# Graph attention layer followed by a top-2 mixture-of-experts layer

A Trainium2 kernel in raw Bass, and a series of changes to it. Each change is traced through the code, then its result is given.

The tokens form 16 groups of 512, and each engine runs its own program, most of them unrolled over steps `t`; a step holds up to five groups at different stages, from first norm to routing. For each routed group the sync engine copies normalised rows into `rows[q]`, the vector engine writes weights, ids and the slot numbers `slot_i[q]`, and gpsimd scatters eight sets of 128 rows into the DRAM tensor `slots`. Expert blocks of 512 rows are then loaded from `slots`, put through the expert's two matrices, weighted into `ys[b]`, and scattered by gpsimd into `moe_rows`. The two expert results of each token are read back and added to `x_all`, which goes out. All ordering between engines and DMAs is by explicit semaphores, with buffers alternating by group parity `q` or block number `b`.

## The inputs

The reference program's inputs, by name, type and shape:

~~~text
x: float32 [128, 64, 128]
adj: int32 [64, 64]
L0_gnn_W: float32 [128, 128]
L0_gnn_a: float32 [256, 1]
L0_ffn_Wg: float32 [8, 128]
L0_ffn_bg: float32 [8]
L0_ffn_W1: float32 [8, 512, 128]
L0_ffn_b1: float32 [8, 512]
L0_ffn_W2: float32 [8, 128, 512]
L0_ffn_b2: float32 [8, 128]
~~~

## The kernel

This version passes the check below. Parts that the changes do not touch are left out, as marked.

~~~python
import concourse.bass as bass
from concourse import mybir
from contextlib import ExitStack
F32 = mybir.dt.float32
F32R = mybir.dt.float32r
BF16 = mybir.dt.bfloat16
I32 = mybir.dt.int32
U32 = mybir.dt.uint32
ALU = mybir.AluOpType
ACT = mybir.ActivationFunctionType
AX = mybir.AxisListType.X
P = 128
NODES = 64
TOKENS = 128 * NODES
D = 128
H = 512
E = 8
SUB = 4
GROUP = SUB * P
GROUPS = TOKENS // GROUP
HC = H // P
WEIGHT, ID = D, D + 1
ROW = D + 2
CAP = TOKENS + GROUP
EPS = 1e-5
SLOPE = 0.2
AHEAD = 4
BATCHES = [slice(0, 1), slice(1, AHEAD)]
BATCH = AHEAD - 1
FULL = TOKENS // GROUP
BUFS = 4
QUADS = 7
POOL_SUMS = 4
PE_SUMS = 7
PE_FIRST = 4
WARM_START, WARM_FIRST = 10, 8
FILL_STEP, FILL_NORM = 3, 8
SURE = 4
SURE_BLOCKS = 2 * SURE
SURE_GROUPS = 11
MOST_BLOCKS = TOKENS * 2 // GROUP + 2 * E
STAGES = 5
MASKED = -1e30
META = 4
LEAD = 2
FIRST = 1
HIGH, LOW = 14, 15
C_IDENT = 0
C_BEFORE = C_IDENT + P
C_EXPERT = C_BEFORE + P
C_BASE = C_EXPERT + 2 * SUB * E
C_TOKEN = C_BASE + SUB * E
C_PAD = C_TOKEN + 2 * SUB
C_FULL = C_PAD + SUB
C_END = C_FULL + FULL
def shape_constants(np):
# ... lines 57 to 59 left out
    c[:, C_EXPERT:C_BASE] = np.tile(np.arange(E), 2 * SUB)
    c[:, C_BASE:C_TOKEN] = np.tile(np.arange(E) * CAP, SUB)
# ... lines 62 to 67 left out
def gnn_moe_kernel(nc, x, adj, w, wt, a, wg_t, bg, w1_t, b1_t, w2_t, b2_t, consts, out):
    ctx = ExitStack()
    with ctx:
        def sb(name, shape, dt=F32):
            return ctx.enter_context(nc.sbuf_tensor(name, shape, dt))
        def sem(name):
            return ctx.enter_context(nc.semaphore(name))
        slots = nc.dram_tensor("expert_slots", [E * CAP + LEAD * GROUP, ROW], F32, kind="Internal").ap()
        moe_rows = nc.dram_tensor("moe_rows", [2 * TOKENS + 2 * GROUP, D], F32, kind="Internal").ap()
# ... lines 77 to 179 left out
        def moe_in(k, g):
            free = E if k == 0 else E - 1
            home = ((w1_raw, w2_raw), (w1_hi, w1_lo, w2_hi))[k][g // free][:, g % free]
            return home.bitcast(F32) if len(home.shape) == 2 else home.bitcast(F32).rearrange("p c d -> p (c d)")
        bank = [ctx.enter_context(nc.psum_tensor(f"bank{n}", [P, 512], F32)) for n in range(8)]
# ... lines 185 to 295 left out
        yt_ps = sem("yt_ps")
        ys_ok = sem("ys_ok")
        stood = sem("stood")
        sum_ok = sem("sum_ok")
        pe_sum_ok = sem("pe_sum_ok")
        final_ok = sem("final_ok")
        out_ok = sem("out_ok")
        due_met = sem("due_met")
        moe_got, moe_got1 = ([sem(f"{n}{g}") for g in range(GROUPS)] for n in ("moe_got", "moe_got1_"))
        x_in = [sem(f"x_in{q}") for q in range(2)]
        rows_out = [[sem(f"rows_out{q}_{half}") for half in range(2)] for q in range(2)]
        scattered = [sem(f"scattered{b}") for b in range(BUFS)]
        def rows_sent(eng, q, n):
            for half in range(2):
                eng.wait_ge(rows_out[q][half], 16 * SUB * n)
        def tiles(ap):
            return ap[:, :].rearrange("p (t j) -> p t j", t=SUB)
        def later(n):
            return not isinstance(n, int) or n > 0
        def norms(gx):
            return 2 if not isinstance(gx, int) or gx + AHEAD < GROUPS else 1
        pe_groups = range(PE_FIRST, PE_FIRST + PE_SUMS)
        sum_banks = [bank[n] for n in range(8) if n != 5]
        def by_steps(eng, step, end=GROUPS + STAGES - 1):
            def at(t):
                step(t, [t - n if 0 <= t - n < GROUPS else None for n in range(STAGES)], t % 2, t // 2)
            for t in range(end):
                at(t)
        def block_bound(eng, e):
            return eng.value_load(until_i[0:1, e:e + 1], min_val=SURE_BLOCKS + 1, max_val=MOST_BLOCKS)
        def pairs_and_rest(eng):
            eng.wait_ge(pairs_ok, 1)
            return [eng.value_load(until_i[0:1, E + n:E + n + 1], min_val=1, max_val=most) for n, most in ((0, 2 * E), (1, 2))]
        def all_sent(eng, pairs, rest):
            for b in range(2):
                eng.wait_ge(scattered[b], pairs * (16 * SUB) + 16 * SUB * QUADS)
            eng.wait_ge(scattered[2], rest * (16 * SUB) + 16 * SUB * QUADS)
            eng.wait_ge(scattered[3], 16 * SUB * (QUADS + 1))
        def load_block(eng, first_row, i):
            eng.wait_ge(xs_ps, i + FIRST)
            eng.wait_ge(meta_ok, i + FIRST)
            eng.dma_start(xs[:, :, :], slots[bass.ds(first_row, GROUP), :].rearrange("(p s) r -> p s r", s=SUB)
                          ).then_inc(xs_in, 16)
        def sure_row(i):
            return i // 2 * CAP + i % 2 * GROUP
        def rest_row(e):
            return e * CAP + (2 * GROUP if e < SURE else 0)
        block = ctx.enter_context(nc.Block())
        @block.sync
        def _(sp):
            sp.dma_start(a_sb[:, :], a).then_inc(c_a, 16)
            sp.dma_start(cst[:, :], consts).then_inc(c_cst, 16)
            sp.dma_start(x_all[:, 0, :, :], x_groups[0]).then_inc(x_in[0], 16)
            sp.dma_start(wt_sb[:, :], wt).then_inc(c_wt, 16)
            sp.wait_ge(int_zeros, 1)
            sp.dma_start(adj_i[0:NODES, 0:NODES], adj).then_inc(c_adj0, 16)
            sp.dma_start(adj_i[NODES:P, NODES:P], adj).then_inc(c_adj1, 16)
            sp.dma_start(w_sb[:, :], w).then_inc(c_w, 16)
            sp.dma_start(x_all[:, 1, :, :], x_groups[1]).then_inc(x_in[1], 16)
            sp.dma_start(wg_sb[:, :], wg_t).then_inc(c_wg, 16)
            sp.dma_start(bg_sb[:, :], bg.partition_broadcast(P)).then_inc(c_bg, 16)
            with sp.Fori(1, GROUPS // 2) as m:
                for q in range(2):
                    sp.wait_ge(x_in[q], 16 * m)
                    sp.dma_start(x_all[:, bass.ds(2 * m + q, 1), :, :],
                                 x_groups[bass.ds(2 * m + q, 1)].rearrange("g p s d -> p g s d")).then_inc(x_in[q], 16)
            sp.dma_start(w1_raw[:, :, :], w1_t).then_inc(c_w1, 16)
            sp.dma_start(w2_raw[:, :, :, :], w2_t).then_inc(c_w2, 16)
            sp.dma_start(b1_sb[:, :, :], b1_t).then_inc(c_b1, 16)
            sp.dma_start(b2_sb[:, :], b2_t).then_inc(c_b2, 16)
            def pass_on(m, q):
                g = 2 * m + q
                xn2_due, sent, passed = [v if isinstance(v, int) else nc.snap(v) for v in
                                         (SUB * g + SUB, 16 * SUB * m, 32 * g)]
                sp.wait_ge(xn2_ok, xn2_due)
                if later(m):
                    for half in range(2):
                        sp.wait_ge(rows_out[q][half], sent)
                if later(g):
                    sp.wait_ge(rowx_ok, passed)
                for k in range(2):
                    sp.dma_start(rows[q][:, k, :, 0:D], xn2[q][:, :, :]).then_inc(rowx_ok, 16)
            for q in range(2):
                pass_on(0, q)
            with sp.Fori(1, SURE_GROUPS // 2 + 1) as m:
                for q in range(2):
                    pass_on(m, q)
            pass_on(SURE_GROUPS // 2 + 1, 0)
            load_block(sp, sure_row(0), 0)
            pass_on(SURE_GROUPS // 2 + 1, 1)
            for q in range(2):
                pass_on(GROUPS // 2 - 1, q)
            sp.wait_ge(table_ok, 1)
            bounds = [SURE_BLOCKS]
            for q in range(2):
                rows_sent(sp, q, GROUPS // 2)
            n = sp.value_load(count_i[0:1, E - 1:E], min_val=0, max_val=TOKENS)
            for k in range(LEAD):
                sp.dma_start(slots[bass.ds(n + ((E - 1) * CAP + (k + 1) * GROUP), GROUP), :].rearrange("(p s) r -> p s r", s=SUB),
                             pad_rows[:, (E - 1) % 2, :, :]).then_inc(beyond_out, 16)
            for e in range(E - 1):
                bounds.append(block_bound(sp, e))
                sp.wait_ge(pads_out, 16 * max(e + 1, 2))
                with sp.Fori(bounds[e], bounds[e + 1]) as i:
                    row = nc.s_assert_within((i - bounds[e]) * GROUP + rest_row(e), rest_row(e), (e + 1) * CAP - GROUP,
                                             skip_runtime_bounds_check_because="an expert has at most TOKENS tokens")
# ... lines 402 to 406 left out
            def read_plane(k, g):
                sp.dma_start(moe_in(k, g), moe_groups[k, g]).then_inc((moe_got, moe_got1)[k][g], 16)
# ... lines 409 to 418 left out
        @block.gpsimd
        def _(pool):
            nc.gpsimd.memset(adj_i[:, :], 0).then_inc(int_zeros, 1)
            nc.gpsimd.memset(pad_rows[:, :, :, :], 0.0).then_inc(row_zeros, 1)
            pool.wait_ge(c_cst, 16)
            pool.wait_ge(row_zeros, 1)
            nc.gpsimd.tensor_copy(pad_rows[:, 0, :, ID].bitcast(I32), cst[:, C_PAD:C_FULL]).then_inc(pads_ok, 1)
            nc.gpsimd.tensor_scalar(pad_rows[:, 1, :, ID].bitcast(I32), cst[:, C_PAD:C_FULL], float(GROUP), None, ALU.add).then_inc(pads_ok, 1)
            pool.wait_ge(pads_ok, 2)
            for q in range(2):
                pool.wait_ge(x_in[q], 16 * (GROUPS // 2))
            for i in range(SURE_BLOCKS):
                nc.gpsimd.dma_start(slots[sure_row(i):sure_row(i) + GROUP, :].rearrange("(p s) r -> p s r", s=SUB),
                                    pad_rows[:, i // 2 % 2, :, :]).then_inc(sure_out, 16)
            pool.wait_ge(sure_out, 16 * SURE_BLOCKS)
            def step(t, groups, q, m):
                gr = groups[4]
                if gr is not None:
                    pool.wait_ge(slot_ok, gr + 1)
                    pool.wait_ge(rowx_ok, 32 * (gr + 1))
                    pool.sem_inc(stood, 1)
                    for k in range(2):
                        for j in range(SUB):
                            if k * SUB + j > 1:
                                pool.wait_ge(rows_out[q][j % 2], 16 * (SUB * (gr // 2) + k * (SUB // 2) + j // 2))
                            nc.gpsimd.indirect_dma_start(
                                out=slots, out_offset=bass.IndirectOffsetOnAxis(
                                    ap=slot_i[q][:, k * SUB + j:k * SUB + j + 1], axis=0),
                                in_=rows[q][:, k, j, :], in_offset=None).then_inc(rows_out[q][j % 2], 16)
            by_steps(pool, step)
            pairs, rest = pairs_and_rest(pool)
            def send_rows(i, b, landings=()):
                pool.wait_ge(ys_ok, i + (FIRST + 2))
                pool.sem_inc(stood, 1)
                for t in range(SUB):
                    if t == SUB // 2 and landings:
                        for of, sent in landings:
                            pool.wait_ge(scattered[of], sent * (16 * SUB))
                        pool.sem_inc(landed, 1)
                    nc.gpsimd.indirect_dma_start(
                        out=moe_rows, out_offset=bass.IndirectOffsetOnAxis(ap=ysi[b][:, t:t + 1], axis=0),
                        in_=ys[b][:, t, :], in_offset=None).then_inc(scattered[b], 16)
            def pool_sum(g):
                pool.wait_ge(moe_got[g], 16)
                x2 = x_all[:, g, :, :].rearrange("p s d -> p (s d)")
                nc.gpsimd.tensor_tensor(x2, x2, moe_in(0, g), ALU.add).then_inc(pool_sum_ok, 1)
            with pool.Fori(0, QUADS) as m:
                for b in range(BUFS):
                    send_rows(BUFS * m + b, b)
            for b in range(BUFS - 1):
                pool.wait_ge(scattered[b], QUADS * (16 * SUB))
            pool.sem_inc(landed, BUFS * QUADS - 1)
            with pool.Fori(0, pairs) as n:
                send_rows(2 * n + BUFS * QUADS, 0, ((3, QUADS), (1, n + QUADS)))
                send_rows(2 * n + (BUFS * QUADS + 1), 1, ((0, n + (QUADS + 1)),))
            with pool.Fori(0, rest) as r:
                send_rows(2 * pairs + r + BUFS * QUADS, 2, ((1, pairs + QUADS), (2, r + QUADS)))
            send_rows(2 * pairs + rest + BUFS * QUADS, 3)
            pool.wait_ge(scattered[2], (rest + QUADS) * (16 * SUB))
            pool.sem_inc(landed, 1)
            pool_sum(GROUPS - POOL_SUMS)
            pool.wait_ge(scattered[3], (QUADS + 1) * (16 * SUB))
            pool.sem_inc(landed, 1)
            for g in range(GROUPS - POOL_SUMS + 1, GROUPS):
                pool_sum(g)
        @block.scalar
        def _(act):
# ... lines 486 to 488 left out
            def high_halves(e):
                act.wait_ge(c_w1, 16)
                act.wait_ge(c_w2, 16)
                nc.scalar.copy(w1_hi[:, bass.ds(e, 1), :].rearrange("p e h -> p (e h)"),
                               w1_raw[:, bass.ds(e, 1), :].rearrange("p e h -> p (e h)"))
                nc.scalar.copy(w2_hi[:, bass.ds(e, 1), :, :].rearrange("p e c d -> p (e c d)"),
                               w2_raw[:, bass.ds(e, 1), :, :].rearrange("p e c d -> p (e c d)")).then_inc(hi_ok, 1)
            act.wait_ge(wa_ps, 1)
            nc.scalar.copy(w_a[:, :, :], ps_setup[:, 0:2 * P].rearrange("p (k j) -> p k j", k=2)).then_inc(wa_ok, 1)
# ... lines 498 to 505 left out
            def gap_exp(gl):
                act.wait_ge(gap_ok, gl + 1)
                nc.scalar.activation(gap_e[:, :], gap[:, :], ACT.Exp).then_inc(gape_ok, 1)
# ... lines 509 to 515 left out
            def turned_prob(g1):
                act.wait_ge(prob_ps, g1 + 1)
                if later(g1):
                    act.wait_ge(av_ps, g1)
                nc.scalar.copy(prob_t[:, :, :], tiles(ps_tp)).then_inc(prob_t_ok, 1)
            def second_root(gx):
                act.wait_ge(var2_ok, gx + 1)
                n = norms(gx)
                nc.scalar.activation(log2_v[:, 0:n, :], var2[:, 0:n, :], ACT.Ln).then_inc(log2_ok, 1)
                act.wait_ge(log2_ok, gx + 1)
                nc.scalar.activation(root2[:, 0:n, :], log2_v[:, 0:n, :], ACT.Exp, scale=-0.5).then_inc(root2_ok, 1)
# ... lines 527 to 534 left out
            def elu_exp(g1):
                for j in range(SUB):
                    last = nc.scalar.activation(hexp[:, j, :], tiles(ps_av)[:, j, :], ACT.Exp, scale=inv_sum[:, j:j + 1])
                last.then_inc(hexp_ok, 1)
            def second_norm(gx, q):
                act.wait_ge(shift_ok, gx + 1)
                if later(gx - 1):
                    act.wait_ge(rowx_ok, 32 * (gx - 1))
                for j in range(SUB):
                    nc.scalar.activation(xn2[q][:, j, :], x_all[:, bass.ds(gx, 1), j, :].rearrange("p g d -> p (g d)"), ACT.Identity, bias=shift[:, j:j + 1],
                                         scale=rstds[:, bass.ds(gx, 1), 0, j]).then_inc(xn2_ok, 1)
            def turned_norm(gx):
                act.wait_ge(xn2_ps, gx + 1)
                if later(gx):
                    act.wait_ge(gate_ps, gx)
                nc.scalar.copy(xn2_t[:, :], ps_t3[:, :]).then_inc(xn2_t_ok, 1)
# ... lines 551 to 586 left out
            def round_x(i):
                act.wait_ge(xs_ps, i + FIRST + 1)
                nc.scalar.copy(xh[:, :], ps_x[:, :]).then_inc(xh_ok, 1)
# ... lines 590 to 596 left out
            def result(i, e):
                act.wait_ge(y_ps, i + 1)
                nc.scalar.activation(yb[:, :], ps_y[:, :], ACT.Identity, bias=b2_sb[:, e:e + 1]
                                     ).then_inc(yb_ok, 1)
            def drain():
                last = GROUPS - 1
                softmax_exp(last)
                turned_prob(last)
                second_root(last - 1)
                gap_exp(last - 2)
                elu_relu(last)
                round_x(0)
                elu_exp(last)
                second_norm(last - 1, 0)
                rows_sent(act, 0, SURE_GROUPS // 2 + 1)
                rows_sent(act, 1, SURE_GROUPS // 2)
                load_block(act, sure_row(1), 1)
                act.wait_ge(c_b1, 16)
                act.wait_ge(c_b2, 16)
                hidden(0, 0, 0)
                turned_norm(last - 1)
                hidden(0, 0, 1)
                second_root(last)
                hidden(0, 0, 2)
                gap_exp(last - 1)
                hidden(0, 0, 3)
                round_x(1)
                load_block(act, sure_row(2), 2)
                second_norm(last, 1)
                turned_norm(last)
                result(0, 0)
                hidden(1, 0, 0)
                hidden(1, 0, 1)
                gap_exp(last)
                hidden(1, 0, 2)
                hidden(1, 0, 3)
                round_x(2)
                load_block(act, sure_row(3), 3)
                result(1, 0)
            def pad(e):
                n = act.value_load(count_i[0:1, e:e + 1], min_val=0, max_val=TOKENS)
                act.dma_start(slots[bass.ds(n + e * CAP, GROUP), :].rearrange("(p s) r -> p s r", s=SUB),
                              pad_rows[:, e % 2, :, :]).then_inc(pads_out, 16)
            by_steps(act, step, GROUPS)
# ... lines 641 to 670 left out
            for g in range(GROUPS):
                act.wait_ge(final_ok, g + 1)
                act.dma_start(out_groups[g], x_all[:, g, :, :]).then_inc(out_ok, 16)
            act.wait_ge(out_ok, 16 * GROUPS)
        @block.vector
        def _(dve):
# ... lines 677 to 694 left out
                last = nc.vector.tensor_scalar(a_rep[:, k, :], ones_b[:, :], a_sb[:, k:k + 1], None, ALU.mult)
            last.then_inc(a_rep_ok, 1)
            dve.wait_ge(c_adj0, 16)
            dve.wait_ge(c_adj1, 16)
            for t in range(SUB):
                last = nc.vector.tensor_scalar(mask_b[:, t, :], adj_i[:, :], 0, MASKED, ALU.is_le, ALU.mult)
            last.then_inc(mask_ok, 1)
            def first_stats(b):
                for g in range(BATCHES[b].start, BATCHES[b].stop):
                    dve.wait_ge(x_in[g % 2], 16 * (g // 2 + 1))
                    for j in range(SUB):
                        last = nc.vector.bn_stats(bn1[:, g - BATCHES[b].start, j, :], x_all[:, g, j, :])
                last.then_inc(stats1_ok, 1)
                dve.wait_ge(stats1_ok, b + 1)
                for g in range(BATCHES[b].start, BATCHES[b].stop):
                    for j in range(SUB):
                        last = nc.vector.bn_aggr(mv1[:, g, j, :], bn1[:, g - BATCHES[b].start, j, :])
                last.then_inc(aggr1_ok, 1)
                dve.wait_ge(aggr1_ok, b + 1)
                nc.vector.tensor_scalar(var1[:, BATCHES[b], :], mv1[:, BATCHES[b], :, 1], EPS, None, ALU.add).then_inc(var1_ok, 1)
            def first_rstd(b):
                n = BATCHES[b].stop - BATCHES[b].start
# ... lines 717 to 721 left out
                dve.wait_ge(square1_ok, 2 * b + 2)
                nc.vector.scalar_tensor_tensor(rstd1[:, BATCHES[b], :], square[:, 0:n, :], 1.5, root[:, 0:n, :], ALU.add, ALU.mult
                                               ).then_inc(rstd1_ok, 1)
            def add_counts(gr):
                of_floor = isinstance(gr, int) and gr == SURE_GROUPS - 1
                dve.wait_ge(rank_ps, gr + 1)
                dve.wait_ge(base_ok, gr + 1)
                nc.vector.tensor_tensor(rank[:, :, :], ps_rank.rearrange("p (t e) -> p t e", t=SUB),
                                        base[:, :, :], ALU.add).then_inc(rank_ok, 1)
                nc.vector.tensor_tensor(count_f[:, bass.ds(gr + 1, 1), :].rearrange("p g e -> p (g e)"), ps_count,
                                        count_f[:, bass.ds(gr, 1), :].rearrange("p g e -> p (g e)"), ALU.add
                                        ).then_inc(floor_ok if of_floor else count_ok, 1)
                if of_floor:
                    dve.wait_ge(floor_ok, 1)
                    nc.vector.tensor_tensor(count_f[:, SURE_GROUPS, :], count_f[:, SURE_GROUPS, :], floor[:, :], ALU.max
                                            ).then_inc(count_ok, 1)
            def add_bases(gr):
                dve.wait_ge(rank_ok, gr + 1)
                nc.vector.tensor_tensor(slot_p[:, :, :, :], chosen[:, :, :, :],
                                        rank[:, None, :, :].to_broadcast([P, 2, SUB, E]), ALU.mult
                                        ).then_inc(slotp_ok, 1)
                dve.wait_ge(count_ok, gr + 1)
                nc.vector.tensor_tensor(base[:, :, :], count_f[:, bass.ds(gr + 1, 1), :].to_broadcast([P, SUB, E]),
                                        cst[:, C_BASE:C_TOKEN].rearrange("p (t e) -> p t e", t=SUB), ALU.add
                                        ).then_inc(base_ok, 1)
            def write_slots(gr, q, m):
                dve.wait_ge(slotp_ok, gr + 1)
                if later(m - 2):
                    rows_sent(dve, q, m - 2)
                with nc.allow_low_precision(reason="one term of a sum is a slot's number, the others are zero"):
                    nc.vector.tensor_reduce(slot_i[q][:, :], slot_p[:, :, :, :].rearrange("p k t e -> p (k t) e"),
                                            AX, ALU.add).then_inc(slot_ok, 1)
            def elu_sum(gx):
                dve.wait_ge(hrelu_ok, gx + 1)
                dve.wait_ge(hexp_ok, gx + 1)
                nc.vector.scalar_tensor_tensor(u[:, :, :], hrelu[:, :, :], 1.0, hexp[:, :, :], ALU.add, ALU.min
                                               ).then_inc(u_ok, 1)
            def residual(gx):
                dve.wait_ge(u_ok, gx + 1)
                nc.vector.scalar_tensor_tensor(x_all[:, bass.ds(gx, 1), :, :].rearrange("p g s d -> p (g s) d"),
                                               u[:, :, :], -1.0,
                                               x_all[:, bass.ds(gx, 1), :, :].rearrange("p g s d -> p (g s) d"),
                                               ALU.add, ALU.add).then_inc(x2_ok, 1)
            def second_stats(gx):
                dve.wait_ge(x2_ok, gx + 1)
                dve.sem_inc(met, 1)
                for j in range(SUB):
                    last = nc.vector.bn_stats(bn2[:, j, :], x_all[:, bass.ds(gx, 1), j, :].rearrange("p g d -> p (g d)"))
                last.then_inc(stats2_ok, 1)
            def next_tokens(gl):
                if later(gl):
                    dve.wait_ge(rowid_ok, gl)
                    dve.wait_ge(token_ok, gl)
                nc.vector.tensor_scalar(token_f[:, :, :], token_f[:, :, :], float(GROUP), None, ALU.add).then_inc(token_ok, 1)
            def second_var(gx):
                dve.wait_ge(stats2_ok, gx + 1)
# ... lines 778 to 792 left out
            def choose(gl):
# ... lines 794 to 797 left out
                nc.vector.tensor_tensor(logit[:, :, :], gate.rearrange("p (t e) -> p t e", t=SUB),
                                        bg_sb[:, None, :].to_broadcast([P, SUB, E]), ALU.add).then_inc(logit_ok, 1)
                dve.wait_ge(logit_ok, gl + 1)
                dve.sem_inc(met, 1)
# ... lines 802 to 818 left out
            def choose_both(gl):
                dve.wait_ge(chosen_ok, gl + 1)
                if later(gl):
                    dve.wait_ge(rank_ps, gl)
                nc.vector.tensor_tensor(chosen_b[:, :, :], chosen[:, 0, :, :], chosen[:, 1, :, :], ALU.add
                                        ).then_inc(chosenb_ok, 1)
            def newton_1(gx):
                dve.wait_ge(root2_ok, gx + 1)
                n = norms(gx)
                nc.vector.tensor_tensor(square2[:, 0:n, :], root2[:, 0:n, :], root2[:, 0:n, :], ALU.mult).then_inc(square2_ok, 1)
            def newton_2(gx):
                n = norms(gx)
                dve.wait_ge(square2_ok, 2 * gx + 1)
                nc.vector.scalar_tensor_tensor(square2[:, 0:n, :], square2[:, 0:n, :], -0.5, var2[:, 0:n, :], ALU.mult, ALU.mult
                                               ).then_inc(square2_ok, 1)
            def newton_3(gx):
                n = norms(gx)
                dve.wait_ge(square2_ok, 2 * gx + 2)
                if later(gx):
                    dve.wait_ge(xn2_ok, SUB * gx)
                nc.vector.scalar_tensor_tensor(rstds[:, bass.ds(gx, 1), 0:n, :].rearrange("p g k s -> p (g k) s"), square2[:, 0:n, :],
                                               1.5, root2[:, 0:n, :], ALU.add, ALU.mult).then_inc(rstd2_ok, 1)
            def second_shift(gx):
                dve.wait_ge(rstd2_ok, gx + 1)
                nc.vector.scalar_tensor_tensor(shift[:, :], mv2[:, :, 0], -1.0,
                                               rstds[:, bass.ds(gx, 1), 0, :].rearrange("p g s -> p (g s)"), ALU.mult, ALU.mult
                                               ).then_inc(shift_ok, 1)
            def gap_sum(gl):
                dve.wait_ge(gape_ok, gl + 1)
                nc.vector.tensor_scalar(gap_1[:, :], gap_e[:, :], 1.0, None, ALU.add).then_inc(gap1_ok, 1)
            def first_weight(gl, q, m):
                if later(m + (q - 2)):
                    rows_sent(dve, 1 - q, m + (q - 2))
                dve.wait_ge(gap1_ok, gl + 1)
                nc.vector.reciprocal(rows[1 - q][:, 0, :, WEIGHT], gap_1[:, :]).then_inc(p1_ok, 1)
            def second_weight(gl, q):
                dve.wait_ge(p1_ok, gl + 1)
                nc.vector.tensor_tensor(rows[1 - q][:, 1, :, WEIGHT], gap_e[:, :], rows[1 - q][:, 0, :, WEIGHT], ALU.mult
                                        ).then_inc(p2_ok, 1)
            def row_ids(gl, q):
                dve.wait_ge(token_ok, gl + 1)
                dve.wait_ge(above_ok, gl + 1)
                nc.vector.scalar_tensor_tensor(rows[1 - q][:, 0, :, ID].bitcast(I32), above[:, :], float(TOKENS), token_f[:, 0, :],
                                               ALU.mult, ALU.add)
                nc.vector.scalar_tensor_tensor(rows[1 - q][:, 1, :, ID].bitcast(I32), above[:, :], -float(TOKENS), token_f[:, 1, :],
                                               ALU.mult, ALU.add).then_inc(rowid_ok, 1)
            def step(t, groups, q, m):
                g0, g1, gx, gl, gr = groups
                if isinstance(t, int) and t == 0:
                    first_stats(0)
                if gr is not None:
                    add_counts(gr)
                    add_bases(gr)
                    write_slots(gr, q, m)
                if gx is not None and norms(gx) > 1:
                    dve.wait_ge(x_in[q], 16 * (m + 2))
                    for j in range(SUB):
                        nc.vector.bn_stats(bn3[:, j, :], x_all[:, bass.ds(gx + AHEAD, 1), j, :].rearrange("p g d -> p (g d)"))
                if gx is not None:
                    elu_sum(gx)
                if g1 is not None:
                    dve.wait_ge(z_ok, g1 + 1)
                    nc.vector.scalar_tensor_tensor(score[:, :, :], z[:, :, :], SLOPE, z[:, :, :], ALU.mult, ALU.max
                                                   ).then_inc(score_ok, 1)
                if g1 is not None:
# ... lines 884 to 888 left out
                if g0 is not None:
                    if isinstance(t, int) and t < len(BATCHES):
                        first_rstd(t)
                    if isinstance(g0, int) and g0 < AHEAD:
                        dve.wait_ge(rstd1_ok, 1 + (g0 >= BATCHES[1].start))
                        rstd_of, mean_of = rstd1[:, g0:g0 + 1, :], mv1[:, g0:g0 + 1, :, 0]
                    else:
                        dve.wait_ge(rstd2_ok, g0 - AHEAD + 1)
                        dve.wait_ge(mean1_ok, g0 - AHEAD + 1)
                        rstd_of, mean_of = rstds[:, bass.ds(g0 - AHEAD, 1), 1, :], mean1[:, bass.ds(g0, 1), :]
                    if later(g0):
                        dve.wait_ge(xn1_ps, g0)
# ... lines 901 to 938 left out
            def low_halves(e):
                dve.wait_ge(hi_ok, e + 1)
                for lo, raw, hi in ((w1_lo[:, bass.ds(e, 1), :], w1_raw[:, bass.ds(e, 1), :], w1_hi[:, bass.ds(e, 1), :]),
                                    (w2_lo[:, bass.ds(e, 1), :, :], w2_raw[:, bass.ds(e, 1), :, :],
                                     w2_hi[:, bass.ds(e, 1), :, :])):
                    flat = "p e h -> p (e h)" if raw is not None and len(raw.shape) == 3 else "p e c d -> p (e c d)"
                    last = nc.vector.tensor_tensor(lo.rearrange(flat), raw.rearrange(flat), hi.rearrange(flat).bitcast(F32),
                                                   ALU.subtract)
                last.then_inc(lo_ok, 1)
            def low_x(i):
                dve.wait_ge(xh_ok, i + 1)
                nc.vector.tensor_tensor(xl[:, :], ps_x[:, :], xh[:, :].bitcast(F32), ALU.subtract).then_inc(xl_ok, 1)
            def keep_meta(i):
                dve.wait_ge(xs_in, 16 * (i + 1))
                nc.vector.tensor_copy(meta[:, bass.ds(i & (META - 1), 1), :, :].rearrange("p n t k -> p (n t) k"),
                                      xs[:, :, WEIGHT:ROW]).then_inc(meta_ok, 1)
            def weigh(i, b, sent):
                kept = (i + META) & (META - 1)
                dve.wait_ge(meta_ok, i + FIRST + 1)
                dve.wait_ge(yt_ps, i + 2)
                if later(sent):
                    dve.wait_ge(scattered[b], sent * (16 * SUB))
                nc.vector.tensor_tensor(ys[b][:, :, :], tiles(ps_yt), meta[:, bass.ds(kept, 1), :, 0].rearrange("p n t -> p (n t)")
                                        [:, :, None].to_broadcast([P, SUB, D]), ALU.mult)
                nc.vector.tensor_copy(ysi[b][:, :], meta[:, bass.ds(kept, 1), :, 1].rearrange("p n t -> p (n t)").bitcast(I32)
                                      ).then_inc(ys_ok, 1)
            def halve(i, c):
# ... lines 966 to 974 left out
                nc.vector.tensor_tensor(hl[:, c, :], hr[c], hh[:, c, :].bitcast(F32), ALU.subtract
                                        ).then_inc(hl_ok, 1)
            def turn(i, b, sent):
                dve.wait_ge(ys_ok, i + 1 + FIRST)
                for c in range(HC):
                    halve(i + 1, c)
                low_x(i + 2)
                weigh(i, b, sent)
            def block_table():
# ... lines 984 to 991 left out
                dve.wait_ge(blocks_ok, 3)
                nc.vector.tensor_tensor_scan(until_f[:, :], ones8[:, :], blocks_m[:, :], float(SURE_BLOCKS), ALU.mult, ALU.add).then_inc(blocks_ok, 1)
                dve.wait_ge(blocks_ok, 4)
                nc.vector.tensor_copy(until_i[:, 0:E], until_f[:, :]).then_inc(table_ok, 1)
            def drain():
                t = GROUPS + 1
                q, m = t % 2, t // 2
                last = GROUPS - 1
                add_counts(last - 2)
                add_bases(last - 2)
                write_slots(last - 2, q, m)
                keep_meta(0)
                low_x(0)
                elu_sum(last)
                residual(last)
                second_stats(last)
                next_tokens(last - 1)
                second_var(last)
                halve(0, 0)
                choose(last - 1)
                choose_both(last - 1)
                halve(0, 1)
                newton_1(last)
                newton_2(last)
                newton_3(last)
                second_shift(last)
                gap_sum(last - 1)
                first_weight(last - 1, q, m)
                second_weight(last - 1, q)
                row_ids(last - 1, q)
                halve(0, 2)
                add_counts(last - 1)
                add_bases(last - 1)
                write_slots(last - 1, 1 - q, (t + 1) // 2)
                halve(0, 3)
                low_x(1)
                next_tokens(last)
                choose(last)
                choose_both(last)
                halve(1, 0)
                gap_sum(last)
                halve(1, 1)
                add_counts(last)
                add_bases(last)
                halve(1, 2)
                halve(1, 3)
                low_x(2)
                weigh(0, 0, 0)
                first_weight(last, 1 - q, (t + 1) // 2)
                second_weight(last, 1 - q)
                row_ids(last, 1 - q)
                write_slots(last, q, (t + 1) // 2)
                block_table()
            by_steps(dve, step, GROUPS + 1)
            drain()
            for b in range(1, BUFS):
                turn(b, b, 0)
                if b > 1:
                    low_halves(b)
            nc.vector.tensor_scalar(until_i[:, E:E + 1], until_f[:, E - 1:E], 0.5, 0.75 - FULL, ALU.mult, ALU.add
                                    ).then_inc(blocks_ok, 1)
            dve.wait_ge(blocks_ok, 5)
            nc.vector.tensor_copy(pairs_f[:, :], until_i[:, E:E + 1]).then_inc(blocks_ok, 1)
            dve.wait_ge(blocks_ok, 6)
            nc.vector.scalar_tensor_tensor(blocks_f[:, 0:1], pairs_f[:, :], -2.0, until_f[:, E - 1:E], ALU.mult, ALU.add
                                           ).then_inc(blocks_ok, 1)
            dve.wait_ge(blocks_ok, 7)
            nc.vector.tensor_scalar(until_i[:, E + 1:E + 2], blocks_f[:, 0:1], float(BUFS * QUADS + 1), None, ALU.subtract
                                    ).then_inc(pairs_ok, 1)
            nc.vector.tensor_scalar(late_f[:, :, :], count_f[:, 2:GROUPS:2, E - 2:E], float(GROUP - 1), 1.0 / GROUP, ALU.add, ALU.mult
                                    ).then_inc(late_ok, 1)
            dve.wait_ge(late_ok, 1)
# ... lines 1064 to 1066 left out
            dve.wait_ge(late_ok, 3)
            nc.vector.tensor_tensor(late_i[:, :, :], late_f[:, :, :], until_f[:, None, E - 3:E - 1].to_broadcast([P, GROUPS // 2 - 1, 2]), ALU.add
                                    ).then_inc(late_ok, 1)
            with dve.Fori(1, BUFS + 1) as m:
                for b in range(BUFS):
                    turn(BUFS * m + b, b, m)
                low_halves(m + 3)
            with dve.Fori(BUFS + 1, QUADS) as m:
                for b in range(BUFS):
                    turn(BUFS * m + b, b, m)
            pairs, rest = pairs_and_rest(dve)
            with dve.Fori(0, pairs) as n:
# ... lines 1079 to 1082 left out
            def low_sum(g):
                dve.wait_ge(moe_got[g], 16)
                x2 = x_all[:, g, :, :].rearrange("p s d -> p (s d)")
                nc.vector.tensor_tensor(x2, x2, moe_in(0, g), ALU.add).then_inc(sum_ok, 1)
            for g in range(PE_FIRST):
                low_sum(g)
# ... lines 1089 to 1091 left out
            for g in range(GROUPS):
# ... lines 1093 to 1100 left out
                else:
                    dve.wait_ge(sum_ok, GROUPS - POOL_SUMS - PE_SUMS)
                nc.vector.tensor_tensor(x2, low, moe_in(1, g), ALU.add).then_inc(final_ok, 1)
        @block.tensor
        def _(pe):
            def warm(n):
                for _ in range(n):
                    nc.tensor.matmul(tiles(ps_tp), ones_b[:, :], ones_b[:, None, :].to_broadcast([P, SUB, P]), start=True, stop=True)
# ... lines 1109 to 1116 left out
            def fill(tile, n):
                for _ in range(n):
                    nc.tensor.matmul(tiles(tile), ident_b[:, :], mask_b[:, :, :], start=True, stop=True)
# ... lines 1120 to 1146 left out
            def norm_turns(gx, q):
                for j in range(SUB):
                    pe.wait_ge(xn2_ok, SUB * gx + (j + 1))
                    last = nc.tensor.transpose(tiles(ps_t3)[:, j, :], xn2[q][:, j, :], ident)
                last.then_inc(xn2_ps, 1)
# ... lines 1152 to 1204 left out
            def transpose_x(i):
                pe.wait_ge(xs_in, 16 * (i + 1))
                for t in range(SUB):
                    last = nc.tensor.transpose(ps_x[:, t * P:(t + 1) * P], xs[:, t, 0:D], ident)
                last.then_inc(xs_ps, 1)
            def transpose_y(i):
                pe.wait_ge(yb_ok, i + (FIRST + 1))
                pe.wait_ge(ys_ok, i + (1 + FIRST))
                for t in range(SUB):
                    last = nc.tensor.transpose(ps_yt[:, t * D:(t + 1) * D], yb[:, t * P:(t + 1) * P], ident)
                last.then_inc(yt_ps, 1)
# ... lines 1216 to 1243 left out
            def drain():
                last = GROUPS - 1
                prob_turns(last)
                attend(last)
                pe.wait_ge(xn1_t_ok, GROUPS)
                transpose_x(0)
                rank(last - 2)
                pe.wait_ge(lo_ok, 1)
                pe.wait_ge(z_ok, GROUPS)
                hidden(0, 0, 0)
                hidden(0, 0, 1)
                pe.wait_ge(xn2_t_ok, last - 1)
                norm_turns(last - 1, 0)
                hidden(0, 0, 2)
                pe.wait_ge(hexp_ok, GROUPS)
                hidden(0, 0, 3)
                pe.wait_ge(count_ok, last - 1)
                gates(last - 1, ps_gate_late)
                transpose_x(1)
                result(0, 0, 0)
                rank(last - 1)
                result(0, 0, 1)
                norm_turns(last, 1)
                result(0, 0, 2)
                pe.wait_ge(count_ok, last)
                gates(last, ps_gate_late)
                result(0, 0, 3)
                for c in range(HC):
                    hidden(1, 0, c)
                rank(last)
                transpose_x(2)
                transpose_y(0)
                for c in range(HC):
                    result(1, 0, c)
# ... lines 1278 to 1299 left out
def kernel(x, adj, L0_gnn_W, L0_gnn_a, L0_ffn_Wg, L0_ffn_bg, L0_ffn_W1, L0_ffn_b1, L0_ffn_W2, L0_ffn_b2):
# ... lines 1301 to 1303 left out
    def laid(v):
        return np.ascontiguousarray(v)
# ... lines 1306 to 1321 left out
    aps = {n: nc.dram_tensor(n, v.shape, mybir.dt.from_np(v.dtype), kind="ExternalInput").ap() for n, v in arrays.items()}
    out = nc.dram_tensor("out", (TOKENS, D), F32, kind="ExternalOutput").ap()
# ... lines 1324 to 1327 left out
~~~

## The check

Each version is built for the chip and then run in the instruction-level simulator with its race detector on. The run must end, and the outputs must be finite and agree with the reference within bounds. A version can fail by a data race (a PSUM bank conflict among them), a semaphore race, a deadlock, NaN or inf, wrong values, a read of memory that it has not written, or a refusal by the build. The simulator fills memory that was never written with NaN and refuses most reads of bytes that still belong to an earlier tile.

## Change 1, to the kernel above

~~~diff
--- before.py
+++ after.py
@@ -439,8 +439,6 @@
                     pool.sem_inc(stood, 1)
                     for k in range(2):
                         for j in range(SUB):
-                            if k * SUB + j > 1:
-                                pool.wait_ge(rows_out[q][j % 2], 16 * (SUB * (gr // 2) + k * (SUB // 2) + j // 2))
                             nc.gpsimd.indirect_dma_start(
                                 out=slots, out_offset=bass.IndirectOffsetOnAxis(
                                     ap=slot_i[q][:, k * SUB + j:k * SUB + j + 1], axis=0),
~~~

The change removes the wait on `rows_out[q][j % 2]` that the gpsimd engine made between the indirect scatters of one group, so it issues all eight back to back. Two things are to be checked: whether every remaining wait on `rows_out` passes only once all the scatters it counts have landed, and whether `slot_i[q]` and `rows[q]` stay unwritten until the scatters that read them have finished.

Each scatter ends in `.then_inc(rows_out[q][j % 2], 16)`. A group issues eight, so each half gets four of them, 64 = `16 * SUB`, and both `rows_sent` and `pass_on` wait for 64 per group on both halves. The next group of the same parity, `gr + 2`, is scattered only once `rowx_ok` reaches `32 * (gr + 3)`. The last 32 of that come from its own `pass_on`, which first waits on both halves for every earlier group of that parity. So while n groups are awaited, no more than 64n can have been posted, and 64n means every scatter has landed.

`write_slots` runs at t = gr + 4, so its `m - 2` is gr // 2, all earlier groups of parity `q`. `first_weight` handles gl = t - 3, and its `m + (q - 2)` is gl // 2 on parity `1 - q`; `second_weight` follows through `p1_ok`, and `row_ids` comes after it in the vector queue, as in `drain()`. Columns `0:D` are copied by `pass_on` behind its own wait. Each scatter reads its own column of `slot_i[q]` and its own `rows[q][:, k, j, :]`, so these full-count waits keep both buffers intact. In `slots` each row goes to its own slot, its rank added to the expert's `base`, so the order in which the eight scatters land does not matter.

Verdict: it passes the check.

Result: the version passed the check.

## Change 2, on top of change 1

~~~diff
--- before.py
+++ after.py
@@ -302,12 +302,8 @@
         out_ok = sem("out_ok")
         due_met = sem("due_met")
         moe_got, moe_got1 = ([sem(f"{n}{g}") for g in range(GROUPS)] for n in ("moe_got", "moe_got1_"))
-        x_in = [sem(f"x_in{q}") for q in range(2)]
-        rows_out = [[sem(f"rows_out{q}_{half}") for half in range(2)] for q in range(2)]
+        x_in, rows_out = ([sem(f"{n}{q}") for q in range(2)] for n in ("x_in", "rows_out"))
         scattered = [sem(f"scattered{b}") for b in range(BUFS)]
-        def rows_sent(eng, q, n):
-            for half in range(2):
-                eng.wait_ge(rows_out[q][half], 16 * SUB * n)
         def tiles(ap):
             return ap[:, :].rearrange("p (t j) -> p t j", t=SUB)
         def later(n):
@@ -366,11 +362,10 @@
             def pass_on(m, q):
                 g = 2 * m + q
                 xn2_due, sent, passed = [v if isinstance(v, int) else nc.snap(v) for v in
-                                         (SUB * g + SUB, 16 * SUB * m, 32 * g)]
+                                         (SUB * g + SUB, 16 * 2 * SUB * m, 32 * g)]
                 sp.wait_ge(xn2_ok, xn2_due)
                 if later(m):
-                    for half in range(2):
-                        sp.wait_ge(rows_out[q][half], sent)
+                    sp.wait_ge(rows_out[q], sent)
                 if later(g):
                     sp.wait_ge(rowx_ok, passed)
                 for k in range(2):
@@ -388,7 +383,7 @@
             sp.wait_ge(table_ok, 1)
             bounds = [SURE_BLOCKS]
             for q in range(2):
-                rows_sent(sp, q, GROUPS // 2)
+                sp.wait_ge(rows_out[q], 16 * 2 * SUB * (GROUPS // 2))
             n = sp.value_load(count_i[0:1, E - 1:E], min_val=0, max_val=TOKENS)
             for k in range(LEAD):
                 sp.dma_start(slots[bass.ds(n + ((E - 1) * CAP + (k + 1) * GROUP), GROUP), :].rearrange("(p s) r -> p s r", s=SUB),
@@ -442,7 +437,7 @@
                             nc.gpsimd.indirect_dma_start(
                                 out=slots, out_offset=bass.IndirectOffsetOnAxis(
                                     ap=slot_i[q][:, k * SUB + j:k * SUB + j + 1], axis=0),
-                                in_=rows[q][:, k, j, :], in_offset=None).then_inc(rows_out[q][j % 2], 16)
+                                in_=rows[q][:, k, j, :], in_offset=None).then_inc(rows_out[q], 16)
             by_steps(pool, step)
             pairs, rest = pairs_and_rest(pool)
             def send_rows(i, b, landings=()):
@@ -606,8 +601,8 @@
                 round_x(0)
                 elu_exp(last)
                 second_norm(last - 1, 0)
-                rows_sent(act, 0, SURE_GROUPS // 2 + 1)
-                rows_sent(act, 1, SURE_GROUPS // 2)
+                act.wait_ge(rows_out[0], 16 * 2 * SUB * (SURE_GROUPS // 2 + 1))
+                act.wait_ge(rows_out[1], 16 * 2 * SUB * (SURE_GROUPS // 2))
                 load_block(act, sure_row(1), 1)
                 act.wait_ge(c_b1, 16)
                 act.wait_ge(c_b2, 16)
@@ -745,7 +740,7 @@
             def write_slots(gr, q, m):
                 dve.wait_ge(slotp_ok, gr + 1)
                 if later(m - 2):
-                    rows_sent(dve, q, m - 2)
+                    dve.wait_ge(rows_out[q], 16 * 2 * SUB * (m - 2))
                 with nc.allow_low_precision(reason="one term of a sum is a slot's number, the others are zero"):
                     nc.vector.tensor_reduce(slot_i[q][:, :], slot_p[:, :, :, :].rearrange("p k t e -> p (k t) e"),
                                             AX, ALU.add).then_inc(slot_ok, 1)
@@ -846,7 +841,7 @@
                 nc.vector.tensor_scalar(gap_1[:, :], gap_e[:, :], 1.0, None, ALU.add).then_inc(gap1_ok, 1)
             def first_weight(gl, q, m):
                 if later(m + (q - 2)):
-                    rows_sent(dve, 1 - q, m + (q - 2))
+                    dve.wait_ge(rows_out[1 - q], 16 * 2 * SUB * (m + (q - 2)))
                 dve.wait_ge(gap1_ok, gl + 1)
                 nc.vector.reciprocal(rows[1 - q][:, 0, :, WEIGHT], gap_1[:, :]).then_inc(p1_ok, 1)
             def second_weight(gl, q):
~~~

The change replaces the two `rows_out` semaphores of each parity with one, drops `rows_sent`, and waits for `16 * 2 * SUB` per group instead. Two things are to be checked: whether each new threshold equals the sum of all increments from the scatters it stands for, and whether no later group's scatters can add to `rows_out[q]` before those of the earlier group have all landed.

A group issues eight scatters, `k` over 2 and `j` over 4, each ending in `.then_inc(rows_out[q], 16)`, which is 128 = `16 * 2 * SUB`. In `pass_on`, `sent` is 128 per earlier group of the parity. The sync engine's last wait on `rows_out[q]` asks 128 * 8 = 1024, all eight groups. ACT asks 768 on `rows_out[0]` and 640 on `rows_out[1]`, six even and five odd groups, the eleven of `SURE_GROUPS`. `write_slots` asks 128 * (m - 2) and `first_weight` 128 * (m + (q - 2)), with the group counts unchanged. Every threshold is a whole number of groups.

Groups 0 and 2 both add to `rows_out[0]`. Group 2 is scattered only when `rowx_ok` is at least 96. The passes of groups 0 and 1 supply 64, and the other 32 come from `pass_on(m, q)` at m = 1, q = 0, which first waits for `rows_out[0]` to reach 128. Until then only group 0's eight scatters have been issued on `rows_out[0]`, so 128 needs all of them. The same chain holds for each m, and odd groups use `rows_out[1]`. No wait asks for part of a group.

Verdict: it passes the check.

Result: the version passed the check.

## Change 3, on top of change 2

~~~diff
--- before.py
+++ after.py
@@ -42,6 +42,7 @@
 STAGES = 5
 MASKED = -1e30
 META = 4
+LOADS = 4
 LEAD = 2
 FIRST = 1
 HIGH, LOW = 14, 15
@@ -302,7 +303,8 @@
         out_ok = sem("out_ok")
         due_met = sem("due_met")
         moe_got, moe_got1 = ([sem(f"{n}{g}") for g in range(GROUPS)] for n in ("moe_got", "moe_got1_"))
-        x_in, rows_out = ([sem(f"{n}{q}") for q in range(2)] for n in ("x_in", "rows_out"))
+        x_in = [sem(f"x_in{n}") for n in range(LOADS)]
+        rows_out = [sem(f"rows_out{q}") for q in range(2)]
         scattered = [sem(f"scattered{b}") for b in range(BUFS)]
         def tiles(ap):
             return ap[:, :].rearrange("p (t j) -> p t j", t=SUB)
@@ -350,11 +352,13 @@
             sp.dma_start(x_all[:, 1, :, :], x_groups[1]).then_inc(x_in[1], 16)
             sp.dma_start(wg_sb[:, :], wg_t).then_inc(c_wg, 16)
             sp.dma_start(bg_sb[:, :], bg.partition_broadcast(P)).then_inc(c_bg, 16)
-            with sp.Fori(1, GROUPS // 2) as m:
-                for q in range(2):
-                    sp.wait_ge(x_in[q], 16 * m)
-                    sp.dma_start(x_all[:, bass.ds(2 * m + q, 1), :, :],
-                                 x_groups[bass.ds(2 * m + q, 1)].rearrange("g p s d -> p g s d")).then_inc(x_in[q], 16)
+            for g in range(2, LOADS):
+                sp.dma_start(x_all[:, g, :, :], x_groups[g]).then_inc(x_in[g], 16)
+            with sp.Fori(1, GROUPS // LOADS) as m:
+                for n in range(LOADS):
+                    sp.wait_ge(x_in[n], 16 * m)
+                    sp.dma_start(x_all[:, bass.ds(LOADS * m + n, 1), :, :],
+                                 x_groups[bass.ds(LOADS * m + n, 1)].rearrange("g p s d -> p g s d")).then_inc(x_in[n], 16)
             sp.dma_start(w1_raw[:, :, :], w1_t).then_inc(c_w1, 16)
             sp.dma_start(w2_raw[:, :, :, :], w2_t).then_inc(c_w2, 16)
             sp.dma_start(b1_sb[:, :, :], b1_t).then_inc(c_b1, 16)
@@ -420,8 +424,8 @@
             nc.gpsimd.tensor_copy(pad_rows[:, 0, :, ID].bitcast(I32), cst[:, C_PAD:C_FULL]).then_inc(pads_ok, 1)
             nc.gpsimd.tensor_scalar(pad_rows[:, 1, :, ID].bitcast(I32), cst[:, C_PAD:C_FULL], float(GROUP), None, ALU.add).then_inc(pads_ok, 1)
             pool.wait_ge(pads_ok, 2)
-            for q in range(2):
-                pool.wait_ge(x_in[q], 16 * (GROUPS // 2))
+            for n in range(LOADS):
+                pool.wait_ge(x_in[n], 16 * (GROUPS // LOADS))
             for i in range(SURE_BLOCKS):
                 nc.gpsimd.dma_start(slots[sure_row(i):sure_row(i) + GROUP, :].rearrange("(p s) r -> p s r", s=SUB),
                                     pad_rows[:, i // 2 % 2, :, :]).then_inc(sure_out, 16)
@@ -439,7 +443,6 @@
                                     ap=slot_i[q][:, k * SUB + j:k * SUB + j + 1], axis=0),
                                 in_=rows[q][:, k, j, :], in_offset=None).then_inc(rows_out[q], 16)
             by_steps(pool, step)
-            pairs, rest = pairs_and_rest(pool)
             def send_rows(i, b, landings=()):
                 pool.wait_ge(ys_ok, i + (FIRST + 2))
                 pool.sem_inc(stood, 1)
@@ -450,7 +453,7 @@
                         pool.sem_inc(landed, 1)
                     nc.gpsimd.indirect_dma_start(
                         out=moe_rows, out_offset=bass.IndirectOffsetOnAxis(ap=ysi[b][:, t:t + 1], axis=0),
-                        in_=ys[b][:, t, :], in_offset=None).then_inc(scattered[b], 16)
+                        in_=ys[b][:, t, :], in_offset=None, compute_op=ALU.add).then_inc(scattered[b], 16)
             def pool_sum(g):
                 pool.wait_ge(moe_got[g], 16)
                 x2 = x_all[:, g, :, :].rearrange("p s d -> p (s d)")
@@ -461,6 +464,7 @@
             for b in range(BUFS - 1):
                 pool.wait_ge(scattered[b], QUADS * (16 * SUB))
             pool.sem_inc(landed, BUFS * QUADS - 1)
+            pairs, rest = pairs_and_rest(pool)
             with pool.Fori(0, pairs) as n:
                 send_rows(2 * n + BUFS * QUADS, 0, ((3, QUADS), (1, n + QUADS)))
                 send_rows(2 * n + (BUFS * QUADS + 1), 1, ((0, n + (QUADS + 1)),))
@@ -694,7 +698,7 @@
             last.then_inc(mask_ok, 1)
             def first_stats(b):
                 for g in range(BATCHES[b].start, BATCHES[b].stop):
-                    dve.wait_ge(x_in[g % 2], 16 * (g // 2 + 1))
+                    dve.wait_ge(x_in[g % LOADS], 16 * (g // LOADS + 1))
                     for j in range(SUB):
                         last = nc.vector.bn_stats(bn1[:, g - BATCHES[b].start, j, :], x_all[:, g, j, :])
                 last.then_inc(stats1_ok, 1)
@@ -864,7 +868,8 @@
                     add_bases(gr)
                     write_slots(gr, q, m)
                 if gx is not None and norms(gx) > 1:
-                    dve.wait_ge(x_in[q], 16 * (m + 2))
+                    of = gx + AHEAD
+                    dve.wait_ge(x_in[of % LOADS], 16 * (of // LOADS + 1))
                     for j in range(SUB):
                         nc.vector.bn_stats(bn3[:, j, :], x_all[:, bass.ds(gx + AHEAD, 1), j, :].rearrange("p g d -> p (g d)"))
                 if gx is not None:
@@ -1038,9 +1043,9 @@
             by_steps(dve, step, GROUPS + 1)
             drain()
             for b in range(1, BUFS):
-                turn(b, b, 0)
                 if b > 1:
                     low_halves(b)
+                turn(b, b, 0)
             nc.vector.tensor_scalar(until_i[:, E:E + 1], until_f[:, E - 1:E], 0.5, 0.75 - FULL, ALU.mult, ALU.add
                                     ).then_inc(blocks_ok, 1)
             dve.wait_ge(blocks_ok, 5)
~~~

The change spreads the `x_in` loads over four semaphores, moves `pairs_and_rest` on gpsimd, puts `low_halves` before `turn`, and makes the `send_rows` scatters add into `moe_rows`. Two things are to be checked: whether `low_halves(b)` finds `hi_ok` reached without needing the `turn(b)` behind it, and whether each `moe_rows` row that is added to holds a defined value with no other write in flight.

`low_halves(b)` opens with `dve.wait_ge(hi_ok, e + 1)`, which is 3 and 4 for b = 2 and 3. The increments come from ACT's `high_halves`, whose body waits for `c_w1` and `c_w2`, both raised by loads on the sync queue; ahead of it ACT's `load_block` for block b + 2 waits for a `meta_ok` that the `keep_meta` in `turn(b - 1)` raises, and that `turn` still stands ahead of `low_halves(b)`. Ahead of the first moved call, the vector queue still holds `weigh(0, 0, 0)` in `drain()` and `turn(1, 1, 0)`, so `ys` for blocks 0 and 1 is written regardless of the swap.

`moe_rows` is declared with `kind="Internal"`, so it arrives without data, and `send_rows` is what gives its rows values. In the version it starts from this scatter is a plain write, which ignores a row's earlier contents. With `compute_op=ALU.add` it becomes an accumulate, and the Trainium skill's page "DMA: Bandwidth & Descriptors" says that an accumulate reads its destination and writes it later. Block 0's first scatter thus reads 128 rows still holding the simulator's NaN fill, and NaN plus `ys[b]` is NaN. One add per row suffices, whatever else is in flight. Every row named in `ysi[b]` becomes NaN; a chip would add leftover bytes.

Verdict: it produces NaN or inf.

Result: the version produced NaN or inf.

~~~text
NonfiniteError: moe_rows has 65536 nan elements, 100%
~~~
